# A change to a kernel

A Trainium2 kernel in raw Bass. Each change is traced through the code before it is run; then its result is given, and at the end why.

## The inputs

From the reference program:

~~~python
kernel_name = 'mk_xattn_ffn_d1_seqx_r4_0f6130'
~~~

The reference program's inputs, by name, type and shape:

~~~text
x: float32 [64, 128, 256]
ctx_768: float32 [64, 128, 192]
mask_BxS2_bk0: bool [64, 128]
L0_xattn_ln_x_g: float32 [192]
L0_xattn_ln_x_b: float32 [192]
L0_xattn_ln_l_g: float32 [256]
L0_xattn_ln_l_b: float32 [256]
L0_xattn_qn_g: float32 [64]
L0_xattn_kn_g: float32 [64]
L0_xattn_Wq: float32 [256, 256]
L0_xattn_Wkv: float32 [512, 192]
L0_xattn_Wlkv: float32 [512, 256]
L0_xattn_Wo: float32 [256, 256]
L0_xattn_bo: float32 [256]
L0_ffn_router_weight: float32 [32, 256]
L0_ffn_router_bias: float32 [32]
L0_ffn_gate_w: float32 [32, 128, 256]
L0_ffn_up_w: float32 [32, 128, 256]
L0_ffn_down_w: float32 [32, 256, 128]
L0_ffn_shared_gate_w: float32 [256, 256]
L0_ffn_shared_up_w: float32 [256, 256]
L0_ffn_shared_down_w: float32 [256, 256]
~~~

## The kernel

This version passes the check below. Parts that the changes do not touch are left out, as marked.

~~~python
import concourse.bass as bass
from concourse import mybir
from contextlib import ExitStack
P = 128
NB, D, DC = 64, 256, 192
H, DH = 4, 64
E, I, TOPK, NG = 32, 128, 4, 4
UNITS = NB // 2
T = NB * P
ROW = D + 2
TILES = (T * TOPK + E * (P - 1)) // P
SLOTS = 8
TILES = -(-TILES // SLOTS) * SLOTS
FILL = 4
NPT = -(-TILES // P)
KC = DC - P
# ... lines 17 to 21 left out
class Unit:
    def __init__(self, i, par):
        self.i, self.par = i, par
        self.n = 2 * i + par
    def __add__(self, d):
        q, r = divmod(self.par + d, 2)
        return Unit(self.i + q, r)
    def exists(self):
        return 0 <= self.n < UNITS
def ge(eng, sem, value):
    if value > 0:
        eng.wait_ge(sem, value)
def upto(value, cap):
    return min(value, cap)
def at(start, n):
    return slice(start, start + n) if isinstance(start, int) else bass.ds(start, n)
def in_order(step, n):
    for s in range(n):
        step(Unit(s // 2, s % 2))
RSQRT_STEPS = 8
N_LINKS = 4 + RSQRT_STEPS
G_LINKS, C_LINKS, R_LINKS = 8, 13, 23
K_LINKS = 1 + RSQRT_STEPS
BLANK_UNIT = 16 * 2 * TOPK // FILL
# ... lines 46 to 58 stand in the diff
        def pb(name, shape):
            return c.enter_context(nc.psum_tensor(name, shape, fp32))
        def sem(name):
            return c.enter_context(nc.semaphore(name))
        x1 = sb("x1", [P, NB, D])
        mr = sb("mr", [P, NB, 2])
        ident = sb("ident", [P, P])
        w_sg = sb("w_sg", [P, 2, 2 * P])
        w_su = sb("w_su", [P, 2, 2 * P])
        w_sd = sb("w_sd", [P, 2, D])
        arena = sb("arena", [P, E * 3 * D])
        used = [0]
        def part(*shape):
            n = 1
            for s in shape:
                n *= s
            v = arena[:, used[0]:used[0] + n]
            used[0] += n
            if len(shape) == 1:
                return v
            names = "abcd"[:len(shape)]
            return v.rearrange(f"p ({' '.join(names)}) -> p {' '.join(names)}",
                               **dict(zip(names, shape)))
        w_lat = part(2, 3 * D)
        w_ctx = part(2, 2 * D)
        w_o = part(2, D)
        c_in = part(2, 2, DC)
        x_hat = part(2, D)
        c_hat = part(2, DC)
        lnT = part(2, 2 * P)
        cT = part(2, 2 * P)
        sq = part(2, 3 * D)
        raw = part(2, 3 * D)
        nqk = part(2, 3 * D)
        qT = part(2, 2, 2, P)
        kT = part(4, 2, 2 * P)
        probs = part(2, H, 2 * P)
        probsT = part(2, 2, H * P)
# ... lines 97 to 102 stand in the diff
        w_r = part(2, E)
        n1T = part(2, 2 * P)
        wj = part(2, TOPK, E)
        pay_last = part(2, TOPK, ROW)
        early = E - -(-late // D)
        w_gu = arena[:, 0:E * 2 * D].rearrange("p (e k n) -> p e k n", e=E, k=2)
        w_dn = arena[:, E * 2 * D:E * 3 * D].rearrange("p (e n) -> p e n", e=E)
        pay = sb("pay", [P, 4, TOPK, ROW])
# ... lines 111 to 121 left out
        mv = sb("mv", [P, 6, 2])
        va, ra, nb = sb("va", [P, 18]), sb("ra", [P, 18]), sb("nb", [P, 6])
# ... lines 124 to 142 left out
        before = sb("before", [P, 2, E], bf16)
# ... lines 144 to 153 left out
        history = sb("history", [P, UNITS, E])
# ... lines 155 to 157 left out
        w4 = sb("w4", [P, 2, TOPK])
        slot = sb("slot", [P, 3, 2, TOPK], i32)
        place = sb("place", [P, 2, TOPK], i32)
        first = sb("first", [P, NPT])
# ... lines 162 to 167 stand in the diff
        ones_e = sb("ones_e", [P, E])
        dest = sb("dest", [P, DESTS, 2], i32)
        ps = [pb(f"ps{n}", [P, 512]) for n in range(5)]
        psS = pb("psS", [P, 2, 2, 2 * P])
        psO = pb("psO", [P, 512])
        consts = sem("consts")
        made = sem("made")
        shared_in = sem("shared_in")
# ... lines 176 to 187 left out
        y_full, y_done = sem("y_full"), sem("y_done")
# ... lines 189 to 192 left out
        scat = [sem("scat0"), sem("scat1")]
        dI, dK, dN, dR, dS = sem("dI"), sem("dK"), sem("dN"), sem("dR"), sem("dS")
        q3, weighed = sem("q3"), sem("weighed")
        placed = sem("placed")
# ... lines 197 to 207 stand in the diff
        flat_p = pad.rearrange("p k n -> p (k n)")
        xsT = flat_p[:, 0:2 * D].rearrange("p (b n) -> p b n", b=2)
        w_now = [flat_p[:, 2 * D:4 * D].rearrange("p (k n) -> p k n", k=2),
# ... lines 211 to 214 left out
        xs_in = [sem(f"xs_in{n}") for n in range(SLOTS)]
        dest_kept, w_ready = sem("dest_kept"), sem("w_ready")
        xst_full, xst_ev, gu_full = sem("xst_full"), sem("xst_ev"), sem("gu_full")
# ... lines 218 to 227 stand in the diff
            return (nqk[:, j, :].rearrange("p (g d) -> p g d", d=DH), raw[:, j, :].rearrange("p (g d) -> p g d", d=DH),
                    (ra[:, 6:18] if j == 0 else rq).rearrange("p (g o) -> p g o", o=1).to_broadcast([P, 12, DH]))
        def paid(u):
            return pay_last if u.n == UNITS - 1 else pay[:, 2 * u.par:2 * u.par + 2]
# ... lines 232 to 237 left out
        def rsqrt(link, y, v, g, t):
            link(nc.vector.tensor_scalar(g.bitcast(i32), v.bitcast(i32), -0.5, float(0x5f3759df), ALU.mult, ALU.add))
            link(nc.vector.tensor_tensor(t, g, g, ALU.mult))
            link(nc.vector.tensor_tensor(t, t, v, ALU.mult))
            link(nc.vector.scalar_tensor_tensor(t, t, -10.0 / 3.0, t, ALU.add, ALU.mult))
            link(nc.vector.scalar_tensor_tensor(g, t, 5.0, g, ALU.add, ALU.mult))
            link(nc.vector.scalar_tensor_tensor(t, g, -27.0 / 1024.0, g, ALU.mult, ALU.mult))
            link(nc.vector.tensor_tensor(t, t, v, ALU.mult))
            link(nc.vector.scalar_tensor_tensor(y, t, 9.0 / 16.0, g, ALU.add, ALU.mult))
        def col(v, a, b):
# ... lines 248 to 260 stand in the diff
                ge(sp, hats, u.n - 1)
                ge(sp, mask_ready, u.n - 1)
                sp.dma_start(x1[:, at(2 * u.n, 2), :],
                             x[at(2 * u.n, 2)].rearrange("j p n -> p j n")).then_inc(loaded[u.par], 16)
                sp.dma_start(c_in[:, u.par], ctx[at(2 * u.n, 2)].rearrange("j p n -> p j n"))\
                  .then_inc(loaded[u.par], 16)
                sp.dma_start(mask_u8[0:1, u.par], mask[0:1, at(2 * u.n, 2), :])\
# ... lines 268 to 282 left out
            ):
                sp.dma_start(dst, src).then_inc(consts, 16)
            load(Unit(0, 1))
            for dst, src in ((w_sg, sgate), (w_su, sup), (w_sd, sdown)):
                sp.dma_start(dst[:, :, :], src.rearrange("(k p) n -> p k n", p=P)).then_inc(shared_in, 16)
# ... lines 288 to 291 left out
            def blank_unit(u):
                ge(sp, blank[u.par], BLANK_UNIT * u.i)
                blank_pages(2 * TOPK * u.n + E, 2 * TOPK, blank[u.par])
            def step(s):
                if (s + 3).exists():
                    load(s + 3)
                if s.exists():
                    blank_unit(s)
            sp.wait_ge(made, MADE)
            load(Unit(1, 0))
            blank_pages(0, E, blank_start)
            in_order(step, UNITS + 2)
            sp.wait_ge(y_done, NB)
# ... lines 305 to 337 stand in the diff
            pool.memset(tri[:, :], 0.0).then_inc(q3, 1)
            pool.memset(ones_sq[:, :], 1.0).then_inc(made, 1)
            pool.memset(ones_row[:, :], 1.0).then_inc(made, 1)
# ... lines 341 to 348 left out
            pool.memset(pad[:, :, D + 1:ROW].bitcast(i32), NOWHERE).then_inc(made, 1)
# ... lines 350 to 354 left out
            pool.iota(place[:, :, :], pattern=[[P * TOPK, 2], [1, TOPK]], base=0,
                      channel_multiplier=TOPK).then_inc(made, 1)
# ... lines 357 to 362 left out
            def mask_bias(u):
# ... lines 364 to 367 left out
                pool.tensor_scalar(mask_row[0:1, u.par, :, 1, 0:P], mask_u8[0:1, u.par], NEG, -NEG,
                                   ALU.mult, ALU.add).then_inc(mask_ready, 1)
            def add_bias(u):
                ge(pool, hats, u.n + 1)
                xu = x1[:, at(2 * u.n, 2), :]
                pool.tensor_tensor(xu, xu, bo_b[:, :].rearrange("p (o n) -> p o n", o=1).to_broadcast([P, 2, D]),
                                   ALU.add).then_inc(biased, 1)
# ... lines 375 to 382 left out
            def weights(u):
                ge(pool, dR, R_LINKS * (u.n + 1))
                pool.tensor_tensor(paid(u)[:, :, :, D:D + 1],
                                   w4[:, :, :].rearrange("p j (k o) -> p j k o", o=1),
                                   wsum[:, :].rearrange("p (j k o) -> p j k o", k=1, o=1).to_broadcast([P, 2, TOPK, 1]),
                                   ALU.mult).then_inc(weighed, 1)
            def scatter(u):
                ge(pool, weighed, u.n + 1)
                ge(pool, rows_ready, u.n + 1)
                if u.n == 0:
                    pool.wait_ge(blank_start, 16 * E // FILL)
                ge(pool, blank[u.par], BLANK_UNIT * (u.i + 1))
                for j in range(2):
                    for k in range(TOPK):
                        pool.indirect_dma_start(
                            lists, bass.IndirectOffsetOnAxis(ap=slots(u)[:, j, k:k + 1], axis=0),
                            paid(u)[:, j, k, :], None).then_inc(scat[u.par], 16)
            def step(s):
                if (s + 2).exists():
                    add_bias(s + 2)
                if (s + -2).exists():
                    places(s + -2)
                if (s + 2).exists():
                    mask_bias(s + 2)
                if (s + -2).exists():
                    weights(s + -2)
                    scatter(s + -2)
# ... lines 410 to 414 left out
            def scatter_tile(t, n):
                pool.wait_ge(dest_kept, t + 1)
                pool.wait_ge(yy_done, t + 1)
                pool.indirect_dma_start(
                    expert_out, bass.IndirectOffsetOnAxis(ap=dest[:, t % DESTS, 1:2], axis=0),
                    yy[n], None, bounds_check=T * TOPK - 1, oob_is_err=False).then_inc(y_out[n], 16)
# ... lines 421 to 423 left out
        def _(pe):
# ... lines 425 to 440 left out
            def turn_n1(u):
                pe.wait_ge(pay_x, 2 * u.n + 2)
                pe.wait_ge(e_x, upto(u.n + 3, UNITS))
                pe.wait_ge(e_k, upto(2 * u.n + 4, NB))
                ge(pe, e_n, u.n)
                for j in range(2):
                    for k in range(2):
                        m = pe.transpose(ps[0][:, k * D + j * P:k * D + (j + 1) * P],
                                         paid(u)[:, j, 0, k * P:(k + 1) * P], ident[:, :])
                m.then_inc(t_n, 1)
# ... lines 451 to 540 left out
            def out_proj(u, j):
                b = 2 * u.n + j
                pe.wait_ge(ot_ev, b + 1)
                pe.wait_ge(pb_free, upto(2 * u.n + 4, NB))
# ... lines 545 to 547 left out
            def logits(u):
                pe.wait_ge(e_n, u.n + 1)
                ge(pe, ranks_read, u.n)
                pe.wait_ge(pc_free, upto(2 * u.n + 6, NB))
                for j in range(2):
                    for k in range(2):
                        m = pe.matmul(ps[4][:, D + j * E:D + (j + 1) * E], n1T[:, k, j * P:(j + 1) * P], w_r[:, k, :],
                                      start=k == 0, stop=k == 1)
                m.then_inc(lg_full, 1)
            def positions(u):
                pe.wait_ge(ch_done, u.n + 1)
                pe.wait_ge(lg_exp, upto(u.n + 1, UNITS))
                pe.wait_ge(pc_free, upto(2 * u.n + 8, NB))
                pe.wait_ge(before_done, u.n + 1)
                for j in range(2):
                    o = ps[4][:, D + (2 + j) * E:D + (3 + j) * E]
                    pe.matmul(o, tri[:, :], chosen[:, u.par, j, :], start=True, stop=False)
                    if j == 1:
                        pe.matmul(o, ones_sq[:, :], chosen[:, u.par, 0, :], start=False, stop=False)
                    pe.matmul(o, ones_sq[:, :], before[:, u.par, :], start=False, stop=True)
                pe.matmul(ps[4][:, D + 4 * E:D + 5 * E], ones_sq[:, :], before[:, 1 - u.par, :],
                          start=True, stop=True).then_inc(pos_full, 1)
            def step(s):
# ... lines 571 to 604 left out
                if cc.exists():
                    logits(cc)
# ... lines 607 to 616 left out
                project_v(Unit(0, 0), j)
            turn_k(Unit(0, 0), 0)
# ... lines 619 to 628 stand in the diff
                for k in range(2):
                    m = pe.transpose(ps[n % 2][:, k * P:(k + 1) * P], xs[n][:, k * P:(k + 1) * P], ident[:, :])
                m.then_inc(xst_full, 1)
            def gate_up(t, n):
# ... lines 633 to 635 left out
                for which in range(2):
                    for k in range(2):
                        m = pe.matmul(ps[2 + n % 2][:, which * P:(which + 1) * P],
# ... lines 639 to 647 stand in the diff
                  .then_inc(dn_full, 1)
            expert_regs = [pe.alloc_register(f"expert{d}") for d in range(4)]
            expert = {}
            def read_expert(t):
                reg = expert_regs[t % 4]
                pe.load(reg, tab[0:1, t:t + 1])
# ... lines 654 to 656 left out
            for t in range(TILES + 1):
                if t < TILES:
                    gate_up(t, t % SLOTS)
                    read_expert(t)
                if t + 2 < TILES:
                    turn_x(t + 2, (t + 2) % SLOTS)
# ... lines 663 to 704 stand in the diff
            def normalise(u):
                act.wait_ge(dN, N_LINKS * (u.n + 1))
                ge(act, t_x, u.n)
                for j in range(2):
                    a = act.activation(x_hat[:, j, :], x1[:, at(2 * u.n + j, 1), :].rearrange("p a n -> p (a n)"),
                                       ACT.Identity, bias=nb[:, j:j + 1], scale=ra[:, j:j + 1])
                a.then_inc(xhat, 1)
                ge(act, t_c, u.n)
                for j in range(2):
                    a = act.activation(c_hat[:, j, :], c_in[:, u.par, j, :],
                                       ACT.Identity, bias=nb[:, 2 + j:3 + j], scale=ra[:, 2 + j:3 + j])
                a.then_inc(hats, 1)
            def rows_to_scatter(u, j):
                if j == 0:
                    act.wait_ge(dN, N_LINKS * (u.n + 4))
                    if paid(u) is not pay_last:
                        ge(act, scat[u.par], 128 * u.i)
                act.activation(paid(u)[:, j, :, 0:D], x1[:, at(2 * u.n + j, 1), :].to_broadcast([P, TOPK, D]),
                               ACT.Identity, bias=nb[:, 4 + j:5 + j], scale=ra[:, 4 + j:5 + j]).then_inc(pay_x, 1)
            def inputs(u):
                act.wait_ge(t_x, u.n + 1)
                ge(act, pc_full, 2 * u.n)
                for k in range(2):
                    a = act.activation(lnT[:, k, :], ps[0][:, k * D:(k + 1) * D], ACT.Identity,
                                       bias=bl[:, k:k + 1], scale=gl[:, k:k + 1])
# ... lines 730 to 732 left out
                act.activation(cT[0:KC, 1, :], ps[1][0:KC, D:2 * D], ACT.Identity,
                               bias=bx[0:KC, 1:2], scale=gx[0:KC, 1:2]).then_inc(e_c, 1)
            def projected_q(u, j):
# ... lines 736 to 740 left out
                act.activation(raw[:, j, 0:2 * D], ps[2][:, :], ACT.Copy).then_inc(pa_free, 1)
            def projected_kv(u, j):
# ... lines 743 to 747 left out
                act.activation(vv[:, 4 * u.par + 2 * j, :, 0:DH],
                               ps[3][:, D:2 * D].rearrange("p (h d) -> p h d", d=DH), ACT.Copy).then_inc(pb_free, 1)
            def values_copy(u, j):
                b = 2 * u.n + j
                act.wait_ge(pc_full, b + 1)
                act.activation(vv[:, 4 * u.par + 2 * j + 1, :, 0:DH],
                               ps[4][:, 0:D].rearrange("p (h d) -> p h d", d=DH), ACT.Copy).then_inc(pc_free, 1)
            def exps(u, j):
# ... lines 756 to 758 left out
                for g in range(H):
                    a = act.activation(probs[:, j, g, :], psS[:, g // 2, g % 2], ACT.Exp,
                                       bias=nmax[:, j, g:g + 1])
# ... lines 762 to 769 left out
            def o_copy(u, j):
# ... lines 771 to 773 left out
                act.activation(oT, psO[:, 0:D], ACT.Copy).then_inc(ot_ev, 1)
            def n1_copy(u):
                act.wait_ge(t_n, u.n + 1)
                ge(act, lg_full, u.n)
                act.activation(n1T.rearrange("p k n -> p (k n)"), ps[0][:, :], ACT.Copy).then_inc(e_n, 1)
            def logit_exp(u):
                act.wait_ge(lg_full, u.n + 1)
                ge(act, ch_done, u.n)
                act.activation(esc[:, :, :].rearrange("p j e -> p (j e)"), ps[4][:, D:D + 2 * E], ACT.Exp,
                               scale=-1.0).then_inc(lg_exp, 1)
# ... lines 784 to 788 left out
            def q_copy(u):
                act.wait_ge(t_q, u.n + 1)
                act.activation(qT[:, u.par].rearrange("p k j n -> p (k j n)"), ps[1][:, :], ACT.Copy,
                               scale=gqk[:, 0:1]).then_inc(e_q, 1)
            def step(s):
# ... lines 794 to 841 left out
            k_copy(Unit(0, 0), 0)
            k_copy(Unit(0, 0), 1)
# ... lines 844 to 852 stand in the diff
                act.activation(xsT[:, n % 2, :], ps[n % 2][:, 0:D], ACT.Copy).then_inc(xst_ev, 1)
            def weights_copy(t, n, e):
                ge(act, gu_full, t - 1)
                act.activation(w_now[n % 2], w_gu[:, at(e, 1)].rearrange("p a k n -> p (a k) n"), ACT.Copy)\
                   .then_inc(w_ready, 1)
            def gate_silu(t, n):
                act.wait_ge(gu_full, t + 1)
                ge(act, hh_done, t - 3)
                act.activation(sg[:, n % 4, :], ps[2 + n % 2][:, 0:P], ACT.Silu).then_inc(sg_done, 1)
            expert_regs = [act.alloc_register(f"next_expert{d}") for d in range(4)]
            expert = {}
            def read_expert(t):
                reg = expert_regs[t % 4]
                act.load(reg, tab[0:1, t:t + 1])
# ... lines 867 to 872 left out
            for t in range(TILES):
                gate_silu(t, t % SLOTS)
                if t + 2 < TILES:
                    weights_copy(t + 2, (t + 2) % SLOTS, expert[t + 2])
                    rows_copy(t + 2, (t + 2) % SLOTS)
# ... lines 878 to 908 stand in the diff
            def chain(order, per_unit, u):
                n = [0]
# ... lines 911 to 917 left out
            def input_statistics(run):
                ge(dve, loaded[run.par], 48 * (run.i + 1))
                for j in range(2):
                    dve.bn_stats(stats[:, j, :], x1[:, at(2 * run.n + j, 1), :].rearrange("p a n -> p (a n)"))
                    m = dve.bn_stats(stats[:, 2 + j, :], c_in[:, run.par, j, :])
                m.then_inc(dI, 1)
            def x1_statistics(run):
# ... lines 925 to 939 left out
            def square_sums(u, j):
                b = 2 * u.n + j
                dve.wait_ge(sq_full, b + 1)
                dve.tensor_reduce(va[:, 6:18] if j == 0 else ss[:, :],
                                  sq[:, j, :].rearrange("p (g d) -> p g d", d=DH), AX, ALU.add).then_inc(ss_done, 1)
                dve.wait_ge(ss_done, b + 1)
            def norms(run):
# ... lines 947 to 950 left out
                if new:
                    dve.tensor_scalar(va[:, 0:2], mv[:, 0:2, 1], 1.0 + LN_EPS, LN_EPS * LN_EPS, ALU.mult, ALU.add)
                lo, hi = 2 if new else 4, 6 if old else 4
                if hi > lo:
                    m = dve.tensor_scalar(va[:, lo:hi], mv[:, lo:hi, 1], LN_EPS, None, ALU.add)
                if heads.exists():
                    square_sums(heads, 0)
                    v = va[:, 6:18]
                    m = dve.tensor_scalar(v, v, 1.0 / DH, RMS_EPS * RMS_EPS, ALU.mult, ALU.max)
# ... lines 960 to 962 left out
                ge(dve, hats, upto(run.n, UNITS))
                ge(dve, pay_x, 2 * (run.n - 3))
# ... lines 965 to 971 stand in the diff
            def scale_first(u):
                dve.wait_ge(pb_free, 2 * u.n + 1)
                ge(dve, t_q, u.n)
                dve.tensor_tensor(*scaling(0), ALU.mult).then_inc(scaled[0], 1)
            def maxima(u, j):
# ... lines 977 to 979 left out
                dve.tensor_reduce(nmax[:, j, :], psS[:, :, :, :].rearrange("p r k n -> p (r k) n"), AX, ALU.max,
                                  negate=True).then_inc(m_done, 1)
            def normalise_o(u, j):
# ... lines 983 to 988 left out
                dve.tensor_tensor(o_n.rearrange("p (k r d) -> p r k d", k=2, r=2),
                                  o[:, :, 0:DH].rearrange("p (r k) d -> p r k d", k=2),
                                  rden[:, :].rearrange("p (r k o) -> p r k o", k=2, o=1).to_broadcast([P, 2, 2, DH]),
                                  ALU.mult).then_inc(on_done, 1)
            def residual(u, j):
# ... lines 994 to 996 left out
                xb = x1[:, at(b, 1), :].rearrange("p a n -> p (a n)")
                dve.tensor_tensor(xb, xb, ps[2 + j][:, 0:D], ALU.add).then_inc(y_done, 1)
            def scale_second(u):
# ... lines 1000 to 1006 left out
                dve.tensor_tensor(*scaling(1), ALU.mult).then_inc(scaled[1], 1)
            def top_scores(u):
                link, n = chain(dR, R_LINKS, u)
                dve.wait_ge(lg_exp, u.n + 1)
                link(dve.tensor_scalar(esc[:, :, :], esc[:, :, :], 1.0, None, ALU.add))
                link(dve.reciprocal(sc[:, :, :], esc[:, :, :]))
                link(dve.tensor_tensor(sfc[:, :, :], sc[:, :, :], rb_b[:, :, :].to_broadcast([P, 2, E]), ALU.add))
                for j in range(2):
                    for g in range(NG):
                        m = dve.max(g8[:, j, g, :], sfc[:, j, 8 * g:8 * g + 8])
                link(m)
            def best_groups(u):
                link, n = chain(dR, R_LINKS, u)
                n[0] = G_LINKS // 2
                link(dve.tensor_tensor(gs[:, :, 0:NG], g8[:, :, :, 0], g8[:, :, :, 1], ALU.add))
                for j in range(2):
                    m = dve.max(m8[:, j, :], gs[:, j, :])
                link(m)
                for j in range(2):
                    m = dve.match_replace(gr[:, j, :], m8[:, j, :], gs[:, j, :], -BIG)
                link(m)
                link(dve.tensor_tensor(gm[:, :, :], gr[:, :, 0:NG], gs[:, :, 0:NG], ALU.not_equal))
            def best_experts(u):
                link, n = chain(dR, R_LINKS, u)
                n[0] = G_LINKS
                for j in range(2):
                    m = dve.tensor_tensor(t36[:, j, 0:E].rearrange("p (g e) -> p g e", g=NG),
                                          sfc[:, j, :].rearrange("p (g e) -> p g e", g=NG),
                                          gm[:, j, :].rearrange("p (g o) -> p g o", o=1).to_broadcast([P, NG, E // NG]),
                                          ALU.mult)
                link(m)
                for j in range(2):
                    m = dve.max(n8[:, j, :], t36[:, j, :])
                link(m)
                for j in range(2):
                    m = dve.match_replace(r36[:, j, :], n8[:, j, :], t36[:, j, :], -BIG)
                link(m)
            def choose_experts(u):
                link, n = chain(dR, R_LINKS, u)
                n[0] = G_LINKS + 3
                ge(dve, pos_full, u.n)
                link(dve.tensor_tensor(chosen[:, u.par], r36[:, :, 0:E], t36[:, :, 0:E], ALU.not_equal))
                dve.tensor_tensor(before[:, 1 - u.par, :], before[:, u.par, :], chosen[:, u.par, 0, :], ALU.add)\
                   .then_inc(ch_done, 1)
                link(dve.tensor_tensor(wts[:, :, :], chosen[:, u.par], sc[:, :, :], ALU.mult))
                dve.tensor_tensor(before[:, 1 - u.par, :], before[:, 1 - u.par, :], chosen[:, u.par, 1, :], ALU.add)\
                   .then_inc(before_done, 1)
                assert n[0] == C_LINKS, n[0]
            def read_ranks(u):
                dve.wait_ge(pos_full, u.n + 1)
                rank = ps[4][:, D + 2 * E:D + 4 * E].rearrange("p (j e) -> p j e", j=2)
                both = [P, 2, E]
                dve.tensor_tensor(later[:, :, :], rank, kept[:, :, :].to_broadcast(both), ALU.is_ge)
                dve.scalar_tensor_tensor(code[:, :, :], rank, 1.0, off[:, :, :].to_broadcast(both), ALU.add, ALU.add)
                dve.tensor_scalar(need_i[:, :], ps[4][:, D + 4 * E:D + 5 * E], float(P - 1), None, ALU.add)\
                   .then_inc(ranks_read, 1)
            def assign(u):
# ... lines 1064 to 1092 left out
                dve.tensor_scalar(slots(u), c8[:, :, 0:TOPK], -1.0, None, ALU.add).then_inc(rows_ready, 1)
                assert n[0] == R_LINKS, n[0]
            def step(s):
# ... lines 1096 to 1132 left out
            x1_statistics(Unit(0, 0))
            norms(Unit(0, 0))
            dve.wait_ge(consts, 16 * CONSTS)
            dve.tensor_tensor(gqk[:, 0:1], gqk[:, 1:2], gqk[:, 2:3], ALU.mult).then_inc(gains, 1)
            dve.wait_ge(gains, 1)
            dve.tensor_scalar(gqk[:, 0:1], gqk[:, 0:1], SCALE, None, ALU.mult).then_inc(gains, 1)
            dve.wait_ge(gains, 2)
            input_statistics(Unit(0, 1))
            x1_statistics(Unit(0, 1))
            norms(Unit(0, 1))
# ... lines 1143 to 1149 stand in the diff
                m.then_inc(dB, 1)
# ... lines 1151 to 1163 stand in the diff
                ge(dve, y_out[n], left(t))
                dve.tensor_scalar(yy[n], dbank[n % 2][:, 0:D], dest[:, t % DESTS, 0:1].bitcast(fp32), None, ALU.mult)\
                   .then_inc(yy_done, 1)
            def keep_dest(t, n):
                dve.wait_ge(xs_in[n], arrived(t))
                ge(dve, y_out[n], left(t - (DESTS - SLOTS)))
                dve.tensor_copy(dest[:, t % DESTS, :], xs[n][:, D:ROW].bitcast(i32)).then_inc(dest_kept, 1)
            for t in range(4):
                keep_dest(t, t)
            for t in range(TILES + 1):
                if t < TILES:
                    hidden(t, t % SLOTS)
                if t + 4 < TILES:
# ... lines 1177 to 1224 stand in the diff
           L0_ffn_shared_gate_w, L0_ffn_shared_up_w, L0_ffn_shared_down_w):
    import numpy as np
    import concourse.bacc as bacc
# ... lines 1228 to 1230 left out
    arrays = dict(
        x=x, ctx=ctx_768, mask=np.asarray(mask_BxS2_bk0).reshape(1, NB, P),
# ... lines 1233 to 1238 left out
        down=np.asarray(L0_ffn_down_w).transpose(2, 0, 1),
# ... lines 1240 to 1250 left out
~~~

## The check

Each version is built for the chip and then run in the instruction-level simulator with its race detector on. The run must end, and the outputs must be finite and agree with the reference within bounds. A version can fail by a data race, a semaphore race, a deadlock, NaN or inf, wrong values, a read of memory that it has not written, or a refusal by the build. The simulator fills memory that was never written with NaN and refuses most reads of bytes that still belong to an earlier tile.

## Change 1, to the kernel above

~~~diff
--- before.py
+++ after.py
@@ -46,13 +46,15 @@
 CONSTS = 20
 MADE = 17
 DESTS = 16
+EARLY = 9
+IN_ARENA = 4
+ER_DEPTH = 4
 def build(nc, x, ctx, mask, ln_x_g, ln_x_b, ln_l_g, ln_l_b, qn_g, kn_g, wq, wkv, wlkv, wo, bo,
           rw, rb, gate, up, down, sgate, sup, sdown, out):
     fp32, bf16, i32, u8 = mybir.dt.float32, mybir.dt.bfloat16, mybir.dt.int32, mybir.dt.uint8
     ALU, ACT, AX = mybir.AluOpType, mybir.ActivationFunctionType, mybir.AxisListType.X
     lists = nc.dram_tensor("lists", [TILES * P, ROW], fp32).ap()
     expert_out = nc.dram_tensor("expert_out", [T * TOPK, D], fp32).ap()
-    tile_table = nc.dram_tensor("tile_table", [NPT * P], i32).ap()
     with ExitStack() as c:
         def sb(name, shape, dt=fp32):
             return c.enter_context(nc.sbuf_tensor(name, shape, dt))
@@ -97,6 +99,7 @@
         o_n = part(D)
         oT = part(D)
         vv = part(4 * 2, H, DH + 1)
+        spare = used[0]
         late = 2 * E + 2 * 2 * P + 2 * TOPK * E + 2 * TOPK * ROW
         assert used[0] <= E * 3 * D - late
         used[0] = E * 3 * D - late
@@ -162,6 +165,7 @@
         page_e = sb("page_e", [P, NPT])
         page_i = sb("page_i", [P, NPT], i32)
         tab_pc = sb("tab_pc", [P, NPT], i32)
+        tab_f = sb("tab_f", [P, NPT])
         tab = sb("tab", [1, NPT * P], i32)
         hist_j = sb("hist_j", [P, UNITS * E], bf16)
         pad = sb("pad", [P, FILL, ROW])
@@ -197,11 +201,11 @@
         biased = sem("biased")
         ranks_read = sem("ranks_read")
         table_made = sem("table_made")
-        table_out, table_in = sem("table_out"), sem("table_in")
+        table_row, table_in = sem("table_row"), sem("table_in")
         dB = sem("dB")
         blank = [sem("blank0"), sem("blank1")]
         blank_start = sem("blank_start")
-        weights_e = sem("weights_e")
+        weights_e, weights_l = sem("weights_e"), sem("weights_l")
         rows = pay.rearrange("p a k n -> p (a k) n")
         xs = [rows[:, n, :] for n in range(SLOTS)]
         yy = [rows[:, SLOTS + n, 0:D] for n in range(SLOTS)]
@@ -218,10 +222,11 @@
         sg_done, hh_done = sem("sg_done"), sem("hh_done")
         dn_full, yy_done = sem("dn_full"), sem("yy_done")
         y_out = [sem(f"y_out{n}") for n in range(SLOTS)]
-        er_in = [sem("er_in0"), sem("er_in1")]
+        er_in = [sem(f"er_in{n}") for n in range(ER_DEPTH)]
         nh, nt_full, nt_ev = sem("nh"), sem("nt_full"), sem("nt_ev")
         sgu_full, ssg_done, sh_done = sem("sgu_full"), sem("ssg_done"), sem("sh_done")
-        sd_full, dC, dD, res_done = sem("sd_full"), sem("dC"), sem("dD"), sem("res_done")
+        sd_full, sx_done = sem("sd_full"), sem("sx_done")
+        dC, dD, res_done = sem("dC"), sem("dD"), sem("res_done")
         stored = [sem("stored0"), sem("stored1")]
         block = c.enter_context(nc.Block())
         def scaling(j):
@@ -248,13 +253,23 @@
             return v[a:b].rearrange("(p o) -> p o", o=1)
         def wide(v):
             return v.rearrange("(a n) -> a n", a=1).to_broadcast([P, v.shape[0]])
-        er = arena[:, 0:2 * 2 * TOPK * D].rearrange("p (a j k n) -> p a j k n", a=2, j=2, k=TOPK)
-        used[0] = 2 * 2 * TOPK * D
-        n1h = part(2, 2, D)
-        ncT = part(2, 2, D)
-        shs, shh = part(2, 2, D), part(2, 2, D)
+        er = arena[:, 0:ER_DEPTH * 2 * TOPK * D].rearrange("p (a j k n) -> p a j k n", a=ER_DEPTH, j=2, k=TOPK)
+        used[0] = ER_DEPTH * 2 * TOPK * D
         esum, e2 = part(2, D), part(2, 2, D)
         res = part(2, 2, D)
+        late_set = [part(2 * D) for _ in range(4)]
+        early_set = [arena[:, spare + n * 2 * D:spare + (n + 1) * 2 * D] for n in range(3)] + [flat_p[:, 0:2 * D]]
+        flat_y = pay[:, 2:4].rearrange("p a k n -> p (a k n)")
+        mid_set = [flat_y[:, n * 2 * D:(n + 1) * 2 * D] for n in range(4)]
+        assert spare + 3 * 2 * D <= E * 3 * D - late
+        def shared_set(u):
+            return early_set if u < IN_ARENA else mid_set if u < EARLY else late_set
+        def n1_of(u):
+            return shared_set(u)[0].rearrange("p (j n) -> p j n", j=2)
+        def n1T_of(u):
+            return shared_set(u)[1].rearrange("p (k n) -> p k n", k=2)
+        def gated(u):
+            return shared_set(u)[2 + u % 2].rearrange("p (m n) -> p m n", m=2)
         @block.sync
         def _(sp):
             def load(u):
@@ -305,33 +320,40 @@
             for k in range(2):
                 for which, w in ((0, gate), (1, up)):
                     sp.dma_start(w_gu[:, :, k, which * I:(which + 1) * I], w[:, k]).then_inc(weights_e, 16)
+            sp.wait_ge(sx_done, 2 * IN_ARENA)
             sp.dma_start(w_dn[:, 0:early], down[:, 0:early]).then_inc(weights_e, 16)
-            sp.wait_ge(table_made, 1)
-            sp.dma_start(tile_table.rearrange("(c p) -> p c", p=P), tab_pc[:, :]).then_inc(table_out, 16)
-            sp.wait_ge(table_out, 16)
-            sp.dma_start(tab[0:1, :], tile_table.rearrange("(a n) -> a n", a=1)).then_inc(table_in, 16)
-            sp.wait_ge(table_in, 16)
             sp.wait_ge(scat[0], 16 * 8 * UNITS // 2)
             sp.wait_ge(scat[1], 16 * 8 * UNITS // 2)
             for par in range(2):
                 sp.wait_ge(blank[par], BLANK_UNIT * UNITS // 2)
             sp.wait_ge(rows_ready, UNITS)
-            sp.dma_start(w_dn[:, early:E], down[:, early:E]).then_inc(weights_e, 16)
             def load_tile(t, n):
                 ge(sp, xst_full, t - SLOTS + 1)
                 ge(sp, dest_kept, t - SLOTS + 1)
                 sp.dma_start(xs[n], lists[at(t * P, P), :]).then_inc(xs_in[n], 16)
             for t in range(TILES):
                 load_tile(t, t % SLOTS)
+                if t == 1:
+                    sp.dma_start(w_dn[:, early:E], down[:, early:E]).then_inc(weights_l, 16)
             for n in range(SLOTS):
                 sp.wait_ge(y_out[n], 16 * (TILES // SLOTS))
             sp.wait_ge(dn_full, TILES)
             er_d = expert_out.rearrange("(b p k) n -> p b k n", p=P, k=TOPK)
-            def load_er(u):
-                ge(sp, dC, u.n - 1)
-                sp.dma_start(er[:, u.par], er_d[:, at(2 * u.n, 2)]).then_inc(er_in[u.par], 16)
-            for s in range(UNITS):
-                load_er(Unit(s // 2, s % 2))
+            out_d = out.rearrange("b p n -> p b n")
+            def load_er(v):
+                ge(sp, dC, v - ER_DEPTH + 1)
+                sp.dma_start(er[:, v % ER_DEPTH], er_d[:, at(2 * v, 2)]).then_inc(er_in[v % ER_DEPTH], 16)
+            def store(v):
+                sp.wait_ge(res_done, v + 1)
+                sp.dma_start(out_d[:, at(2 * v, 2), :], res[:, v % 2]).then_inc(stored[v % 2], 16)
+            for v in range(ER_DEPTH):
+                load_er(v)
+            for v in range(UNITS):
+                if v + ER_DEPTH < UNITS:
+                    load_er(v + ER_DEPTH)
+                store(v)
+            for m in stored:
+                sp.wait_ge(m, 16 * UNITS // 2)
         @block.gpsimd
         def _(pool):
             pool.memset(ident[:, :], 0.0).then_inc(q3, 1)
@@ -619,10 +641,66 @@
             turn_k(Unit(0, 0), 1)
             turn_q(Unit(0, 0))
             turn_inputs(Unit(0, 1))
-            in_order(step, UNITS + 2)
+            in_order(step, UNITS)
+            dbank = [psS[:, 0].rearrange("p a n -> p (a n)"), psS[:, 1].rearrange("p a n -> p (a n)")]
+            def shared_turn(u):
+                pe.wait_ge(nh, u + 1)
+                ge(pe, nt_ev, u)
+                for j in range(2):
+                    for k in range(2):
+                        m = pe.transpose(psO[:, k * D + j * P:k * D + (j + 1) * P],
+                                         n1_of(u)[:, j, k * P:(k + 1) * P], ident[:, :])
+                m.then_inc(nt_full, 1)
+            def shared_up(u, mm):
+                pe.wait_ge(nt_ev, u + 1)
+                ge(pe, sh_done, 2 * u - 1 + mm)
+                for which, w in ((0, w_sg), (1, w_su)):
+                    for k in range(2):
+                        m = pe.matmul(ps[2 + mm][:, which * D:(which + 1) * D], w[:, k, mm * P:(mm + 1) * P],
+                                      n1T_of(u)[:, k, :], start=k == 0, stop=k == 1)
+                m.then_inc(sgu_full, 1)
+            def shared_down(u):
+                pe.wait_ge(sh_done, 2 * u + 2)
+                for j in range(2):
+                    ge(pe, sx_done, 2 * u + j - 1)
+                    for mm in range(2):
+                        m = pe.matmul(dbank[j][:, 0:D], gated(u)[:, mm, j * P:(j + 1) * P], w_sd[:, mm, :],
+                                      start=mm == 0, stop=mm == 1)
+                    m.then_inc(sd_full, 1)
+            def table_as_row():
+                pe.wait_ge(table_made, 1)
+                for q in range(NPT):
+                    m = pe.matmul(ps[4][0:1, q * P:(q + 1) * P], tab_f[:, q:q + 1], ident[:, :], start=True, stop=True)
+                m.then_inc(table_row, 1)
+            last = Unit(UNITS // 2 - 1, 1)
+            pe.wait_ge(shared_in, 16 * 3)
+            pe.wait_ge(y_done, NB - 1)
+            shared_turn(0)
+            for u in range(EARLY + 1):
+                if u < EARLY:
+                    shared_up(u, 0)
+                if u + 1 < EARLY:
+                    shared_turn(u + 1)
+                if u == 0:
+                    pe.wait_ge(y_done, NB)
+                if u < EARLY:
+                    shared_up(u, 1)
+                if u == 0:
+                    turn_n1(last)
+                if u == 1:
+                    positions(last + -1)
+                    logits(last)
+                if u == 3:
+                    positions(last)
+                if u == EARLY:
+                    table_as_row()
+                if u >= 1:
+                    shared_down(u - 1)
             pe.wait_ge(rows_ready, UNITS)
-            pe.wait_ge(table_in, 16)
-            pe.wait_ge(weights_e, 16 * 6)
+            pe.wait_ge(sh_done, 2 * EARLY)
+            pe.wait_ge(sx_done, 2 * EARLY)
+            pe.wait_ge(table_in, 1)
+            pe.wait_ge(weights_e, 16 * 5)
             def turn_x(t, n):
                 pe.wait_ge(xs_in[n], arrived(t))
                 ge(pe, xst_ev, t - 1)
@@ -639,9 +717,10 @@
                                       w_now[n % 2][:, k, which * I:(which + 1) * I],
                                       xsT[:, n % 2, k * P:(k + 1) * P], start=k == 0, stop=k == 1)
                 m.then_inc(gu_full, 1)
-            dbank = [psS[:, 0].rearrange("p a n -> p (a n)"), psS[:, 1].rearrange("p a n -> p (a n)")]
             def down_proj(t, n, e):
                 pe.wait_ge(hh_done, t + 1)
+                if t == 0:
+                    pe.wait_ge(weights_l, 16)
                 ge(pe, yy_done, t - 1)
                 pe.matmul(dbank[n % 2][:, 0:D], hh[:, n % 4, :],
                           w_dn[:, at(e, 1), :].rearrange("p a n -> p (a n)"), start=True, stop=True)\
@@ -663,42 +742,16 @@
                 if t >= 1:
                     down_proj(t - 1, (t - 1) % SLOTS, expert[t - 1])
             pe.wait_ge(yy_done, TILES)
-            pe.wait_ge(shared_in, 16 * 3)
-            def shared_turn(u):
-                pe.wait_ge(nh, u.n + 1)
-                ge(pe, nt_ev, u.n)
-                for j in range(2):
-                    for k in range(2):
-                        m = pe.transpose(ps[0][:, k * D + j * P:k * D + (j + 1) * P],
-                                         n1h[:, u.par, j, k * P:(k + 1) * P], ident[:, :])
-                m.then_inc(nt_full, 1)
-            def shared_up(u, mm):
-                pe.wait_ge(nt_ev, u.n + 1)
-                ge(pe, sh_done, 2 * u.n - 1 + mm)
-                for which, w in ((0, w_sg), (1, w_su)):
-                    for k in range(2):
-                        m = pe.matmul(ps[1 + 2 * mm + which][:, 0:D], w[:, k, mm * P:(mm + 1) * P],
-                                      ncT[:, u.par, k, :], start=k == 0, stop=k == 1)
-                m.then_inc(sgu_full, 1)
-            def shared_down(u):
-                pe.wait_ge(sh_done, 2 * u.n + 2)
-                for j in range(2):
-                    ge(pe, res_done, 2 * u.n + j - 1)
-                    for mm in range(2):
-                        m = pe.matmul(dbank[j][:, 0:D], shh[:, u.par, mm, j * P:(j + 1) * P], w_sd[:, mm, :],
-                                      start=mm == 0, stop=mm == 1)
-                    m.then_inc(sd_full, 1)
-            def step(s):
-                if s.exists():
-                    shared_up(s, 0)
-                if (s + -1).exists():
-                    shared_down(s + -1)
-                if (s + 1).exists():
-                    shared_turn(s + 1)
-                if s.exists():
-                    shared_up(s, 1)
-            shared_turn(Unit(0, 0))
-            in_order(step, UNITS + 1)
+            shared_turn(EARLY)
+            for u in range(EARLY, UNITS + 1):
+                if u < UNITS:
+                    shared_up(u, 0)
+                if u + 1 < UNITS:
+                    shared_turn(u + 1)
+                if u < UNITS:
+                    shared_up(u, 1)
+                if u >= EARLY + 1:
+                    shared_down(u - 1)
         @block.scalar
         def _(act):
             act.wait_ge(made, MADE)
@@ -844,9 +897,47 @@
             act.wait_ge(gains, 2)
             q_copy(Unit(0, 0))
             inputs(Unit(0, 1))
-            in_order(step, UNITS + 2)
-            act.wait_ge(table_in, 16)
-            act.wait_ge(weights_e, 16 * 6)
+            in_order(step, UNITS)
+            def norm_again(u):
+                ge(act, nt_full, u)
+                for j in range(2):
+                    b = 2 * u + j
+                    a = act.activation(n1_of(u)[:, j, :], x1[:, b, :], ACT.Identity,
+                                       bias=mr[:, b, 0:1], scale=mr[:, b, 1:2])
+                a.then_inc(nh, 1)
+            def turned(u):
+                act.wait_ge(nt_full, u + 1)
+                ge(act, sgu_full, 2 * u)
+                act.activation(shared_set(u)[1], psO[:, :], ACT.Copy).then_inc(nt_ev, 1)
+            def shared_silu(u, mm):
+                act.wait_ge(sgu_full, 2 * u + mm + 1)
+                ge(act, sd_full, 2 * (u - 1))
+                act.activation(gated(u)[:, mm, :], ps[2 + mm][:, 0:D], ACT.Silu).then_inc(ssg_done, 1)
+            last = Unit(UNITS // 2 - 1, 1)
+            norm_again(0)
+            turned(0)
+            for u in range(EARLY):
+                if u + 1 < EARLY:
+                    if u + 1 == IN_ARENA:
+                        act.wait_ge(scat[1], 128 * (UNITS // 2 - 1))
+                    norm_again(u + 1)
+                if u == 1:
+                    act.wait_ge(blank_start, 16 * E // FILL)
+                    for par in range(2):
+                        act.wait_ge(blank[par], BLANK_UNIT * UNITS // 2)
+                shared_silu(u, 0)
+                if u + 1 < EARLY:
+                    turned(u + 1)
+                shared_silu(u, 1)
+                if u == 0:
+                    rows_to_scatter(last, 0)
+                    rows_to_scatter(last, 1)
+                    n1_copy(last)
+                if u == 1:
+                    logit_exp(last)
+            act.wait_ge(table_in, 1)
+            act.wait_ge(weights_e, 16 * 5)
+            act.wait_ge(sd_full, 2 * EARLY)
             def rows_copy(t, n):
                 act.wait_ge(xst_full, t + 1)
                 ge(act, gu_full, t - 1)
@@ -878,31 +969,15 @@
                 if t + 4 < TILES:
                     read_expert(t + 4)
             act.wait_ge(dn_full, TILES)
-            out_d = out.rearrange("b p n -> p b n")
-            def turned(u):
-                act.wait_ge(nt_full, u.n + 1)
-                ge(act, sgu_full, 2 * (u.n - 1))
-                act.activation(ncT[:, u.par].rearrange("p k n -> p (k n)"), ps[0][:, :], ACT.Copy).then_inc(nt_ev, 1)
-            def shared_silu(u, mm):
-                act.wait_ge(sgu_full, 2 * u.n + mm + 1)
-                ge(act, sh_done, 2 * (u.n - 2) + mm + 1)
-                act.activation(shs[:, u.par, mm, :], ps[1 + 2 * mm][:, 0:D], ACT.Silu).then_inc(ssg_done, 1)
-            def store(u):
-                act.wait_ge(res_done, 2 * u.n + 2)
-                act.dma_start(out_d[:, at(2 * u.n, 2), :], res[:, u.par]).then_inc(stored[u.par], 16)
-            def step(s):
-                if s.exists():
-                    shared_silu(s, 0)
-                if (s + 1).exists():
-                    turned(s + 1)
-                if s.exists():
-                    shared_silu(s, 1)
-                if (s + -1).exists():
-                    store(s + -1)
-            turned(Unit(0, 0))
-            in_order(step, UNITS + 1)
-            for s in stored:
-                act.wait_ge(s, 16 * UNITS // 2)
+            norm_again(EARLY)
+            turned(EARLY)
+            for u in range(EARLY, UNITS):
+                if u + 1 < UNITS:
+                    norm_again(u + 1)
+                shared_silu(u, 0)
+                if u + 1 < UNITS:
+                    turned(u + 1)
+                shared_silu(u, 1)
         @block.vector
         def _(dve):
             dve.wait_ge(made, MADE)
@@ -965,7 +1040,7 @@
                 rsqrt(link, ra[:, lo:top], va[:, lo:top], ry[:, lo:top], rt[:, lo:top])
                 if old:
                     u = run + -3
-                    dve.tensor_copy(mr[:, at(2 * u.n, 2), 0:1], mv[:, 4:6, 0:1])
+                    dve.scalar_tensor_tensor(mr[:, at(2 * u.n, 2), 0], mv[:, 4:6, 0], -1.0, ra[:, 4:6], ALU.mult, ALU.mult)
                     dve.tensor_copy(mr[:, at(2 * u.n, 2), 1:2], ra[:, 4:6].rearrange("p (j o) -> p j o", o=1))
                 link(dve.scalar_tensor_tensor(nb[:, lo:hi], mv[:, lo:hi, 0], -1.0, ra[:, lo:hi], ALU.mult, ALU.mult))
                 assert n[0] == N_LINKS
@@ -1143,7 +1218,43 @@
             scale_first(Unit(0, 0))
             square_sums(Unit(0, 0), 1)
             scale_second(Unit(0, 0))
-            in_order(step, UNITS + 2)
+            in_order(step, UNITS)
+            def shared_hidden(u, mm):
+                dve.wait_ge(ssg_done, 2 * u + mm + 1)
+                g = gated(u)[:, mm, :]
+                dve.tensor_tensor(g, g, ps[2 + mm][:, D:2 * D], ALU.mult).then_inc(sh_done, 1)
+            dbank = [psS[:, 0].rearrange("p a n -> p (a n)"), psS[:, 1].rearrange("p a n -> p (a n)")]
+            def add_shared(u):
+                for j in range(2):
+                    dve.wait_ge(sd_full, 2 * u + j + 1)
+                    xb = x1[:, 2 * u + j, :]
+                    dve.tensor_tensor(xb, xb, dbank[j][:, 0:D], ALU.add).then_inc(sx_done, 1)
+            def shared_step(u):
+                shared_hidden(u, 0)
+                shared_hidden(u, 1)
+                if u >= 1:
+                    add_shared(u - 1)
+            last = Unit(UNITS // 2 - 1, 1)
+            x1_statistics(last + 3)
+            norms(last + 3)
+            shared_hidden(0, 0)
+            top_scores(last + -1)
+            best_groups(last + -1)
+            shared_hidden(0, 1)
+            best_experts(last + -1)
+            choose_experts(last + -1)
+            shared_step(1)
+            read_ranks(last + -1)
+            assign(last + -1)
+            shared_step(2)
+            top_scores(last)
+            best_groups(last)
+            best_experts(last)
+            choose_experts(last)
+            shared_step(3)
+            read_ranks(last)
+            assign(last)
+            shared_step(4)
             for q in range(NPT):
                 m = dve.tensor_scalar(hist_j[:, :], history[:, :, :].rearrange("p u e -> p (u e)"), first[:, q:q + 1],
                                       0.0, ALU.is_le, ALU.add, accum_out=page_e[:, q:q + 1])
@@ -1151,13 +1262,19 @@
                 dve.wait_ge(dB, q + 1)
             dve.tensor_copy(page_i[:, :], page_e[:, :]).then_inc(dB, 1)
             dve.wait_ge(dB, NPT + 1)
-            dve.tensor_scalar(tab_pc[:, :], page_i[:, :], E - 1, None, ALU.bitwise_and).then_inc(table_made, 1)
+            dve.tensor_scalar(tab_pc[:, :], page_i[:, :], E - 1, None, ALU.bitwise_and).then_inc(dB, 1)
+            dve.wait_ge(dB, NPT + 2)
+            dve.tensor_copy(tab_f[:, :], tab_pc[:, :]).then_inc(table_made, 1)
+            for u in range(5, EARLY):
+                shared_step(u)
+            dve.wait_ge(table_row, 1)
+            dve.tensor_copy(tab[0:1, :], ps[4][0:1, 0:NPT * P]).then_inc(table_in, 1)
+            add_shared(EARLY - 1)
             def hidden(t, n):
                 dve.wait_ge(sg_done, t + 1)
                 ge(dve, dn_full, t - 3)
                 dve.tensor_tensor(hh[:, n % 4, :], sg[:, n % 4, :], ps[2 + n % 2][:, P:2 * P], ALU.mult)\
                    .then_inc(hh_done, 1)
-            dbank = [psS[:, 0].rearrange("p a n -> p (a n)"), psS[:, 1].rearrange("p a n -> p (a n)")]
             def weigh_result(t, n):
                 dve.wait_ge(dn_full, t + 1)
                 dve.wait_ge(dest_kept, t + 1)
@@ -1177,48 +1294,27 @@
                     keep_dest(t + 4, (t + 4) % SLOTS)
                 if t >= 1:
                     weigh_result(t - 1, (t - 1) % SLOTS)
-            def norm_again(u):
-                ge(dve, nt_full, u.n - 1)
-                for j in range(2):
-                    b = at(2 * u.n + j, 1)
-                    m = dve.tensor_scalar(n1h[:, u.par, j, :], x1[:, b, :].rearrange("p a n -> p (a n)"),
-                                          mr[:, b, 0:1].rearrange("p a n -> p (a n)"),
-                                          mr[:, b, 1:2].rearrange("p a n -> p (a n)"), ALU.subtract, ALU.mult)
-                m.then_inc(nh, 1)
-            def shared_hidden(u, mm):
-                dve.wait_ge(ssg_done, 2 * u.n + mm + 1)
-                ge(dve, sd_full, 2 * (u.n - 1))
-                dve.tensor_tensor(shh[:, u.par, mm, :], shs[:, u.par, mm, :], ps[2 + 2 * mm][:, 0:D], ALU.mult)\
-                   .then_inc(sh_done, 1)
-            def sum_rows(u):
-                dve.wait_ge(er_in[u.par], 16 * (u.i + 1))
-                dve.tensor_tensor(e2, er[:, u.par, :, 0:2, :], er[:, u.par, :, 2:4, :], ALU.add).then_inc(dC, 1)
-                dve.wait_ge(dC, u.n + 1)
+            def sum_rows(v):
+                dve.wait_ge(er_in[v % ER_DEPTH], 16 * (v // ER_DEPTH + 1))
+                four = er[:, v % ER_DEPTH]
+                dve.tensor_tensor(e2, four[:, :, 0:2, :], four[:, :, 2:4, :], ALU.add).then_inc(dC, 1)
+                dve.wait_ge(dC, v + 1)
                 dve.tensor_tensor(esum, e2[:, :, 0, :], e2[:, :, 1, :], ALU.add).then_inc(dD, 1)
-                dve.wait_ge(dD, 2 * u.n + 1)
-                ge(dve, stored[u.par], 16 * u.i)
-                dve.tensor_tensor(res[:, u.par], esum, x1[:, at(2 * u.n, 2), :], ALU.add).then_inc(dD, 1)
-                dve.wait_ge(dD, 2 * u.n + 2)
-            def add_shared(u):
-                for j in range(2):
-                    dve.wait_ge(sd_full, 2 * u.n + j + 1)
-                    dve.tensor_tensor(res[:, u.par, j, :], res[:, u.par, j, :], dbank[j][:, 0:D], ALU.add)\
-                       .then_inc(res_done, 1)
-            def step(s):
-                if s.exists():
-                    shared_hidden(s, 0)
-                if (s + -1).exists():
-                    sum_rows(s + -1)
-                if s.exists():
-                    shared_hidden(s, 1)
-                if (s + -1).exists():
-                    add_shared(s + -1)
-                if (s + 2).exists():
-                    norm_again(s + 2)
-            dve.wait_ge(dn_full, TILES)
-            norm_again(Unit(0, 0))
-            norm_again(Unit(0, 1))
-            in_order(step, UNITS + 1)
+                dve.wait_ge(dD, v + 1)
+                dve.wait_ge(sx_done, 2 * v + 2)
+                ge(dve, stored[v % 2], 16 * (v // 2))
+                dve.tensor_tensor(res[:, v % 2], esum, x1[:, at(2 * v, 2), :], ALU.add).then_inc(res_done, 1)
+            summed = 0
+            for u in range(EARLY, UNITS + 1):
+                if u < UNITS:
+                    shared_hidden(u, 0)
+                    shared_hidden(u, 1)
+                if u > EARLY:
+                    add_shared(u - 1)
+                while summed < min(u, (u - EARLY + 1) * UNITS // (UNITS - EARLY + 1)):
+                    sum_rows(summed)
+                    summed += 1
+            assert summed == UNITS
 def kernel(x, ctx_768, mask_BxS2_bk0, L0_xattn_ln_x_g, L0_xattn_ln_x_b, L0_xattn_ln_l_g, L0_xattn_ln_l_b,
            L0_xattn_qn_g, L0_xattn_kn_g, L0_xattn_Wq, L0_xattn_Wkv, L0_xattn_Wlkv, L0_xattn_Wo, L0_xattn_bo,
            L0_ffn_router_weight, L0_ffn_router_bias, L0_ffn_gate_w, L0_ffn_up_w, L0_ffn_down_w,
~~~

### Trace

1. The diff, hunk by hunk.
 - Constants: `EARLY = 9`, `IN_ARENA = 4`, `ER_DEPTH = 4`. The DRAM `tile_table` goes.
 - `spare = used[0]` marks the arena gap. `tab_f` is new SBUF.
 - Semaphores: `table_row`, `weights_l` and `sx_done` are new, and `er_in` grows to four.
 - Views: `er` is four deep. `early_set`, `mid_set` and `late_set` hold n1, n1T and two gated buffers.
 - Sync: `w_dn` early waits on `sx_done`, late goes to `weights_l`, the table round trip is removed, and stores move here.
 - Tensor: `in_order(step, UNITS)`, then nine shared units interleaved with the routing tail, using `psO`, `ps[0]`, `ps[2]`, `ps[3]`, `psS`, `ps[4]`.
 - Scalar: the same shortening; `norm_again` moves here.
 - Vector: `mr` column 0 becomes -mean*rstd; the tail is written out by hand among `shared_step` calls; `add_shared` writes `x1`; `sum_rows` is reworked.

2. Arena space. The parts up to `vv` sum to 20128 elements (7296 through `sq`, 10368 through `nqk`, 15488 through `probs`, 18048 through `oT`, plus 2080). `late` = 64 + 512 + 256 + 2064 = 2896, so the late area starts at 21680. `early_set` ends at 20128 + 1536 = 21664, inside by 16 elements, and the assert holds. The early `w_dn` load covers 16384 to 21504 (`early` = 32 - 12 = 20), overlapping `early_set`. `sp.wait_ge(sx_done, 2 * IN_ARENA)` is 8, reached only after units 0 to 3 are added. This closes.

3. `mid_set` lies in `pay[:, 2:4]`: 2064 elements hold 4 * 512 = 2048. Its last scatter user is unit 29, since unit 31 uses `pay_last`. The Scalar engine waits `scat[1]` >= 128 * 15 = 1920 before `norm_again(4)`. Could unit 31's scatters fill that count? They need `rows_ready` 32 from `assign(last)`, which follows `shared_step(3)`, whose `ssg_done` 7 comes from a silu placed after that wait. They cannot.

4. Pad as a gated buffer. Unit 1 writes `flat_p[:, 0:2 * D]`, the source of the blank DMAs. Before `shared_silu(1, 0)` the Scalar engine waits `blank_start` 128 and both `blank` at 32 * 16 = 512, which is all of them. Closed.

5. `mr` now crosses engines. The Vector engine writes it before the final link of `norms`, whose `dN` the Scalar engine has awaited in `rows_to_scatter` for that unit. The Trainium skill describes the Vector queue as strict FIFO. `x * rstd + (-mean * rstd)` equals the old form. Closed.

6. PSUM at the handover. `shared_turn(0)` writes `psO`; `out_proj(31, 1)` already waited `ot_ev` 64, so the copy out is over. `shared_up(0, 0)` writes `ps[2]` after `y_done` 63 and `shared_up(0, 1)` writes `ps[3]` after 64. Refills wait `sh_done` 2u-1 and 2u. No two engines meet in a bank here.

7. The tail by hand, `last.n` = 31, iteration 0.
 - Tensor: `shared_turn(0)`, `shared_up(0,0)`, `shared_turn(1)`, `shared_up(0,1)`, `turn_n1(31)`.
 - Scalar: `norm_again(0)`, `turned(0)`, `norm_again(1)`, `shared_silu(0,0)`, `turned(1)`, `shared_silu(0,1)`, `rows_to_scatter(31)`, `n1_copy(31)`.
 - Vector: `norms` for run 34 (so `dN` reaches the 35 runs wanted), `shared_hidden(0,0)`, `top_scores(30)`, `best_groups(30)`, `shared_hidden(0,1)`, `best_experts(30)`, `choose_experts(30)`.
 Every wait is met: `pay_x` 64 from the Scalar rows, `t_n` 32 from the turn, `ssg_done` 2 from the second silu. `shared_down` does not run, because of `if u >= 1`.

8. Iteration 1 on the Tensor engine, in program order: `shared_up(1,0)` (`sh_done` 1, met), `shared_turn(2)` (`nh` 3, met by `norm_again(2)`), `shared_up(1,1)` (`sh_done` 2, met), then `positions(last + -1)`. The latter waits `ch_done` 31 and `before_done` 31, both from `choose_experts(30)`, and raises `pos_full` to 31. Next is `logits(last)`, and only after it `shared_down(0)`.

9. What does `logits(last)` need? `ge(pe, ranks_read, u.n)` with `u.n` = 31, so `ranks_read` >= 31. The shown increment is at the end of `read_ranks`, once per unit. The 31st is `read_ranks(30)`, which cannot have run in the shortened step loop because it waits `pos_full` 31, first reached by `positions(30)` in step 8.

10. Where is `read_ranks(30)` on the Vector engine? The lines are `choose_experts(last + -1)`, `shared_step(1)`, `read_ranks(last + -1)`. `shared_step(1)` runs `shared_hidden(1,0)` and `shared_hidden(1,1)`, both fed by iteration 1's `shared_up`, and then `if u >= 1: add_shared(u - 1)`, which is `add_shared(0)`. Its first line is `dve.wait_ge(sd_full, 1)`.

11. Who raises `sd_full`? Only `shared_down`, by `m.then_inc(sd_full, 1)`. Its first call is `shared_down(0)`, at the end of Tensor iteration 1, behind `logits(last)`. Could an earlier call exist? `if u >= 1: shared_down(u - 1)` makes none at u = 0, and the old shared block was removed. So `sd_full` stays 0.

12. The ring: Tensor is held in `logits(31)` for `ranks_read` 31; Vector is held in `add_shared(0)` for `sd_full` 1 and reaches `read_ranks(30)` only afterwards; Tensor reaches `shared_down(0)` only after `logits(31)`. A wait in an engine's program stops all its later work, and the Tensor reordering that the Trainium skill allows only pulls weight loads ahead. Neither the Scalar engine nor Pool raises either semaphore. Could the omitted step bodies change the counts? `read_ranks(30)` depends on `positions(30)`, which is in the printed tail, and `logits(31)` is printed after it, so the ring does not rest on those lines.

13. Remaining places, briefly. The table row uses 3 * 128 = 384 columns of `ps[4]`, within one bank; `table_made` orders `tab_f`. `weights_e` counts 4 + 1 = 5 transfers, matching `16 * 5`; `weights_l` is awaited before the first down projection. `er_in` waits 16 * (v // 4 + 1), with reuse held by `dC`. None of these comes before the ring.

14. Weighing: buffers, banks and counts close, and no race is found ahead of the tail. The circular wait between `logits(last)` and `add_shared(0)` holds on every schedule, and no output is stored before it. The forecast is a hang in iteration 1 of the early shared loop.

Verdict before the run: it deadlocks (chance of passing: 4 in 100).

### Result

The version deadlocked.

~~~text
DeadlockException: Deadlock detected!
simulate(): machine quiescent with 11 timeline(s) still parked — deadlock:
  Core 0: PE waits for DVE, DVE waits for PE.
  Core 0: PE is stuck at I-9109 (EventSemaphore, just before kernel.py:576): ranks_read (Sem158) is 30 and must be >= 31. DVE I-30651 (TensorScalarPtr, kernel.py:1136) would add 1, but comes 4 instructions after I-30645, where DVE is stuck; 1 more instruction would add to it.
  Core 0: DVE is stuck at I-30645 (TensorTensor, kernel.py:1231): sd_full (Sem203) is 0 and must be >= 1. PE I-9116 (Matmult, kernel.py:667) would add 1, but comes 6 instructions after I-9109, where PE is stuck; 63 more instructions would add to it.
  Core 0: ACT is stuck at I-19714 (EventSemaphore, just before kernel.py:835): lg_full (Sem141) is 31 and must be >= 32. PE I-9113 (Matmult, kernel.py:576) would add 1, but comes 4 instructions after I-9109, where PE is stuck.
  Core 0: PL is stuck at I-2574 (TensorTensor, kernel.py:407): dR (Sem152) is 703 and must be >= 713. DVE I-30655 (TensorScalarPtr, kernel.
~~~

## Trying a fix

Step 12 names the ring: PE I-9109 is the `ranks_read` wait of `logits(last)`, 30 against 31; DVE I-30645 is the `sd_full` wait of `add_shared(0)`, 0 against 1. ACT's `lg_full` 31 follows from it. Reading the ranks before `shared_step(1)` breaks the ring.

~~~diff
--- before.py
+++ after.py
@@ -1244,6 +1244,6 @@
             best_experts(last + -1)
             choose_experts(last + -1)
+            read_ranks(last + -1)
             shared_step(1)
-            read_ranks(last + -1)
             assign(last + -1)
             shared_step(2)
~~~

`read_ranks(30)` needs only `pos_full` 31, and `positions(30)` needs nothing from `shared_step(1)`: `sh_done` 2 comes from unit 0. Then `ranks_read` 31 frees `logits(31)` and `shared_down(0)`, which feeds `add_shared(0)`. Iterations 2 to 9 close when followed wait by wait, and counts stay. The risk is a race or wrong value hidden behind the hang, or a left-out wait in `assign`; both seem less likely than a pass. Chance of passing: 82 in 100.

The patched version passed the check.

The run bears out that, with the Tensor engine's order as it stands, Vector must read the ranks of unit 30 before it waits for the shared result of unit 0; it was not made on a chip. The patch cures the ring by swapping two calls and keeps the early shared loop. In Vector's program, `shared_hidden(1, 0)` and `shared_hidden(1, 1)` now stand behind the `pos_full` wait of `read_ranks(last + -1)`. The patch adds no wait and changes no count.

## Why change 1 failed

A wait holds all later work of its engine's program, so two engines may not each place the call that feeds the other behind its own wait. The rule comes from the code and the message. Before the change `in_order(step, UNITS + 2)` ran the routing tail with no shared-expert call in it, and the shared block stood after the expert tiles. The Trainium skill's page on debugging hangs lists an unsatisfiable set of semaphore waits as a cause, so a chip would hang too.

The trace in hindsight. Steps 8 to 12 decided it and hold. The recounts agree: arena parts 20128, late start 21680, `early` 20, `scat[1]` 1920, `blank` 512, table row 384 columns. Step 9 leans on a step loop whose body is left out, and the printed `ranks_read` of 30 settles it. The pass of the patched version supports steps 2 to 6 and 13 in the simulator only, for the patch leaves those buffers and counts alone.

To carry over. When work is interleaved by hand across engine programs, write each engine's calls in order for every iteration and check that the call raising a semaphore does not stand behind a wait that depends on the waiting engine's later work.
